# A change to a kernel

A Trainium2 kernel in raw Bass. Each change is traced through the code before it is run; then its result is given, and at the end why.

## The inputs

The reference program's inputs, by name, type and shape:

~~~text
x: float32 [128, 64, 384]
adj: int32 [128, 64, 64]
L0_gnn_W1: float32 [384, 384]
L0_gnn_b1: float32 [384]
L0_gnn_W2: float32 [384, 384]
L0_gnn_b2: float32 [384]
L0_gnn_W3: float32 [384, 384]
L0_gnn_b3: float32 [384]
L0_gnn_W4: float32 [384, 384]
L0_gnn_b4: float32 [384]
L1_gnn_E: float32 [80, 128]
L1_gnn_Wadj: float32 [384, 384]
L1_gnn_badj: float32 [384]
L1_gnn_Wrev: float32 [384, 384]
L1_gnn_brev: float32 [384]
L1_gnn_Wself: float32 [384, 384]
L1_gnn_bself: float32 [384]
L1_gnn_Wr: float32 [384, 128]
L1_gnn_br: float32 [384]
L1_gnn_Wrr: float32 [384, 128]
L1_gnn_brr: float32 [384]
~~~

## The kernel

This version passes the check below. Parts that the changes do not touch are left out, as marked.

~~~python
from contextlib import ExitStack
import concourse.bass as bass
from concourse import mybir
F32 = mybir.dt.float32
F32R = mybir.dt.float32r
F16 = mybir.dt.float16
I32 = mybir.dt.int32
ALU = mybir.AluOpType
ACT = mybir.ActivationFunctionType
AX = mybir.AxisListType
P = 128
GRAPHS, N, D = 128, 64, 384
TILES = 4
W = TILES * P
ST = GRAPHS * N // W
C = D // P
R = 128
REL, REL_REV = 1, 41
EPS = 1e-5
H_SCALE = 64.0
F_SCALE = 1024.0
ATT_SCALE = 1.0 / (28.0 * H_SCALE * H_SCALE)
BIG = 1e9 / ATT_SCALE
LO = 32
J_YZ = 0
J_T = (6, 7, 13)
J_X1 = (8, 9, 11, 12)
J_ADJT = 10
J_ATT = 13
J_AGG = (14, 15, 16, 20, 21, 22)
J_H2T = 17
J_SELF, J_ADJ, J_REV = (25, 26, 29, 34), (23, 27, 30, 35), (24, 28, 31, 39)
J_FT, J_AT = 32, 33
J_HT = 36
N_SELF, N_ADJ, N_REV = (3, 4, 7, 10), (1, 5, 8, 11), (2, 6, 9, 12)
class Turn:
    def __init__(self, it, u):
        self.it, self.u = it, u
    def plus(self, n):
        return Turn(self.it, self.u + n)
    @property
    def par(self):
        return self.u % 2
    @property
    def index(self):
        return self.it * 2 + self.u
    def count(self, per, k):
        return self.it * (2 * per) + (self.u * per + k)
    def dma(self, per, k):
        return (self.it + self.u // 2) * (16 * per) + 16 * k
def wait(eng, sem, value):
    if isinstance(value, int) and value <= 0:
        return
    eng.wait_ge(sem, value)
def build(nc, x, adj, w0, b0, E, w1, b1, Wr, br, Wrr, brr, out):
# ... lines 56 to 60 left out
    with ExitStack() as ctx:
        def sb(name, shape, dt=F32):
            return ctx.enter_context(nc.sbuf_tensor(name, shape, dt))
        def sem(name):
            return ctx.enter_context(nc.semaphore(name))
        bank = [ctx.enter_context(nc.psum_tensor(f"bank{i}", [P, 512], F32)) for i in range(8)]
        def ps(job, n=512):
            return bank[job % 8][:, 0:n]
        names = ("G", "W34T", "W3T", "WadjT", "WrevT", "WselfT")
# ... lines 70 to 78 left out
        bias0 = sb("bias0", [P, D])
        b4bc = sb("b4bc", [P, D])
        rows = sb("rows", [64, D])
        rows_b = sb("rows_b", [64, D])
        rows_r = sb("rows_r", [64, D], F32R)
        rank = sb("rank", [64, D], F32R)
        id32 = sb("id32", [P, P])
        id16 = sb("id16", [P, P], F16)
        minus_half = sb("minus_half", [P, TILES])
        xin = sb("xin", [P, 2, TILES, D])
        x1 = sb("x1", [P, 2, TILES, D])
        h = sb("h", [P, TILES, D])
        h_hi = sb("h_hi", [P, 2, TILES, D], F16)
        h_lo = sb("h_lo", [P, 2, TILES, D], F16)
        h2_hi = sb("h2_hi", [P, TILES, D], F16)
        h2_lo = sb("h2_lo", [P, TILES, D], F16)
        hT = sb("hT", [P, C, W])
        hT_hi = sb("hT_hi", [P, C, W], F32R)
        hT_lo = sb("hT_lo", [P, C, W], F32R)
        tT = sb("tT", [P, C, W])
        yz_hi = sb("yz_hi", [P, C, TILES, 2 * P], F32R)
        yz_lo = sb("yz_lo", [P, C, TILES, 2 * P], F32R)
        st6 = sb("st6", [P, 2, TILES, 6])
        mv = sb("mv", [P, 2, TILES, 2])
        ve = sb("ve", [P, 2, TILES])
        rstd = sb("rstd", [P, 2, TILES])
# ... lines 105 to 110 left out
        adj_b = sb("adj_b", [P, 2, TILES, 2 * P], F16)
# ... lines 112 to 128 left out
        zm = sb("zm", [P, TILES, N])
        fsum = sb("fsum", [P, TILES])
        frec = sb("frec", [P, TILES])
        Fn = sb("Fn", [P, TILES, P])
        An = sb("An", [P, TILES, P])
        AT = sb("AT", [P, TILES, P])
        fa_hi = sb("fa_hi", [P, TILES, 2 * P], F16)
        fa_lo = sb("fa_lo", [P, TILES, 2 * P], F16)
        def staged(flat, k):
            return flat[:, k * C * D:(k + 1) * C * D].rearrange("p (c d) -> p c d", c=C)
# ... lines 139 to 150 left out
        ident_ready, consts_ready, zeros_ready = sem("ident_ready"), sem("consts_ready"), sem("zeros_ready")
        prep_dve, prep_full, prep_hi, prep_lo = sem("prep_dve"), sem("prep_full"), sem("prep_hi"), sem("prep_lo")
        yz_full = sem("yz_full")
        hT_full = sem("hT_full")
# ... lines 155 to 167 left out
        s_tT = sem("s_tT")
        s_h2 = sem("s_h2")
        s_h2_hi = sem("s_h2_hi")
        s_adjT = sem("s_adjT")
        s_drow = sem("s_drow")
        s_h2T_hi = sem("s_h2T_hi")
        s_agg_hi = sem("s_agg_hi")
        s_sc = sem("s_sc")
        s_exp = sem("s_exp")
        s_zexp = sem("s_zexp")
        s_h = sem("s_h")
        s_h_hi = sem("s_h_hi")
        s_fT_hi = sem("s_fT_hi")
        s_AT = sem("s_AT")
        s_af_hi = sem("s_af_hi")
        v_yz_lo = sem("v_yz_lo")
        v_hT_lo = sem("v_hT_lo")
        v_x1 = sem("v_x1")
        v_st = sem("v_st")
        v_mv = sem("v_mv")
        v_ve = sem("v_ve")
        v_nmr = sem("v_nmr")
        v_h2_lo = sem("v_h2_lo")
        v_h2T_lo = sem("v_h2T_lo")
        v_agg_lo = sem("v_agg_lo")
# ... lines 193 to 209 left out
        g_h_lo = sem("g_h_lo")
        g_hT = sem("g_hT")
        FULL = {"G": 1, "W4T": 4, "b1W2": 7, "bias": 8, "W34T": 9, "W3T": 12, "WrT": 15, "WrrT": 16,
                "WadjT": 17, "WrevT": 20, "rows": 23, "WselfT": 24}
        PREP_BANK = {"G": (0, 1, 2), "W4T": (3, 6, 7), "b1W2": (4,), "bias": (4,), "W34T": (0, 1, 3),
                     "W3T": (2, 5, 6), "WrT": (7,), "WrrT": (4,), "WadjT": (0, 1, 3), "rows": (5,),
                     "WrevT": (2, 6, 7), "WselfT": (3, 4, 5)}
        def prep_bank(name, c=0, n=D):
            return bank[PREP_BANK[name][c]][:, 0:n]
        block = ctx.enter_context(nc.Block())
        def turns(eng, body, last):
            body(Turn(0, 0))
            body(Turn(0, 1))
            with eng.Fori(1, ST // 2 - 1) as it:
                body(Turn(it, 0))
                body(Turn(it, 1))
            body(Turn(ST // 2 - 1, 0))
            last(Turn(ST // 2 - 1, 1))
        def is_last(t, ahead):
            return isinstance(t.it, int) and t.index + ahead >= ST
        @block.sync
        def _(sp):
            def load(t):
                sp.dma_start(xin[:, t.par], x_v[t.index]).then_inc(x_in[t.par], 16)
            def load_adj(t):
                sp.dma_start(adj_i[:, t.par], adj_v[t.index]).then_inc(adj_in[t.par], 16)
            def row(v):
                return v.rearrange("(a d) -> a d", a=1)
            def natural(w):
                return w.rearrange("(c p) d -> p c d", p=P)
            for c in range(C):
                for to, w in ((W1n, W1), (W2n, W2)):
                    sp.dma_start(to[:, c], w[c * P:(c + 1) * P]).then_inc(w12_in[c], 16)
            load(Turn(0, 0))
            sp.dma_start(W4n, natural(W4)).then_inc(w_in["W4"], 16)
# ... lines 245 to 247 left out
            for to, v in ((b1c, b0[0]), (b3c, b0[2])):
                sp.dma_start(to[:], v.rearrange("(c p) -> p c", p=P), allow_slow_non_contiguous=True).then_inc(c_in, 16)
            for to, v in ((bias0, b0[2]), (b4bc, b0[3])):
                sp.dma_start(to[:], row(v).broadcast_to([P, D])).then_inc(c_in, 16)
            sp.dma_start(W3n[:], natural(W3)).then_inc(w_in["W3"], 16)
            load_adj(Turn(0, 0))
            load_adj(Turn(0, 1))
            for k, w in enumerate((Wr, Wrr)):
                sp.dma_start(WrN[:, k], w.rearrange("(c p) r -> p c r", p=P)).then_inc(r_in, 16)
            sp.wait_ge(consts_ready, 3)
            for part in (0, LO):
                for k, v in enumerate((br, brr, b1[0], b1[1], b1[2])):
# ... lines 260 to 268 left out
            def turn(t):
                if not is_last(t, 2):
                    sp.wait_ge(g_xb, t.count(4, 4))
                    load(t.plus(2))
                    sp.wait_ge(v_adj, t.count(7, 7))
                    load_adj(t.plus(2))
                for i in range(TILES):
                    wait(sp, v_out, t.count(4, i + 1))
                    sp.dma_start(out_v[t.index][:, i], x1[:, t.par, i]).then_inc(out_sent[t.par], 16)
            turns(sp, turn, turn)
            for par in range(2):
                sp.wait_ge(out_sent[par], 16 * TILES * ST // 2)
        @block.gpsimd
        def _(pool):
            nc.gpsimd.memset(id32[:], 0.0).then_inc(zeros_ready, 1)
            nc.gpsimd.memset(id16[:], 0.0).then_inc(zeros_ready, 1)
            pool.wait_ge(zeros_ready, 2)
            for m in (id32, id16):
                nc.gpsimd.affine_select(out=m[:], in_=m[:], compare_op=ALU.not_equal, fill=1.0, base=0,
                                        pattern=[[-1, P]], channel_multiplier=1).then_inc(ident_ready, 1)
            nc.gpsimd.memset(minus_half[:], -0.5).then_inc(consts_ready, 1)
            nc.gpsimd.memset(relL[:], 0.0).then_inc(consts_ready, 1)
            nc.gpsimd.memset(rows_b[:], 0.0).then_inc(consts_ready, 1)
            for m in (adj_b, Fn, An):
                nc.gpsimd.memset(m[:], 0.0).then_inc(consts_ready, 1)
            nc.gpsimd.memset(dcol[:], 0.0).then_inc(consts_ready, 1)
            pool.wait_ge(consts_ready, 7)
            nc.gpsimd.memset(dcol[:, :, 0:2, 4], 1.0).then_inc(consts_ready, 1)
            def rstd_of(t, ready, signal, ln, part):
                pool.wait_ge(*ready)
                nc.gpsimd.tensor_tensor(rstd[:, ln, part], ve[:, ln, part], minus_half[:, part],
                                        ALU.pow).then_inc(signal, 1)
            def norm0(t):
                wait(pool, s_h_hi, t.count(4, 0))
                rstd_of(t, (v_ve0, t.count(1, 1)), g_rstd0, 0, slice(0, TILES))
                wait(pool, yz_full, t.count(6, -6))
                for i in range(TILES):
                    pool.wait_ge(s_h_hi, t.count(4, i + 1))
                    nc.gpsimd.tensor_tensor(h_lo[:, t.par, i], h[:, i], h_hi[:, t.par, i],
                                            ALU.subtract).then_inc(g_h_lo, 1)
            def add_bias(t):
                wait(pool, out_sent[t.par], t.dma(4, 0))
                pool.wait_ge(x_in[t.par], t.dma(1, 1))
                for i in range(TILES):
                    nc.gpsimd.tensor_tensor(x1[:, t.par, i], xin[:, t.par, i], bias0[:], ALU.add).then_inc(g_xb, 1)
            def join_hT(t):
                for c in range(C):
                    pool.wait_ge(v_hT_lo, t.count(3, c + 1))
                    wait(pool, att_full, t.count(1, 0))
                    nc.gpsimd.tensor_tensor(hT[:, c], hT_hi[:, c].bitcast(F32), hT_lo[:, c].bitcast(F32),
                                            ALU.add).then_inc(g_hT, 1)
            def turn(t):
                if not is_last(t, 1):
                    join_hT(t.plus(1))
                    add_bias(t.plus(1))
                for i in range(TILES):
                    rstd_of(t, (v_ve, t.count(4, i + 1)), g_rstd, 1, slice(i, i + 1))
                if not is_last(t, 2):
                    norm0(t.plus(2))
            pool.wait_ge(consts_ready, 1)
            norm0(Turn(0, 0))
            join_hT(Turn(0, 0))
            norm0(Turn(0, 1))
            pool.wait_ge(prep_full, FULL["rows"])
            pool.wait_ge(prep_dve, 9)
            add_bias(Turn(0, 0))
            turns(pool, turn, turn)
        @block.scalar
        def _(act):
            def norm0(t):
                act.wait_ge(x_in[t.par], t.dma(1, 1))
                act.wait_ge(v_nmr0, t.count(1, 1))
                wait(act, v_h2_lo, t.count(4, -4))
                wait(act, g_h_lo, t.count(4, 0))
                for i in range(TILES):
                    nc.scalar.activation(h[:, i], xin[:, t.par, i], ACT.Relu, bias=nmr[:, 0, i:i + 1],
                                         scale=rstd[:, 0, i:i + 1]).then_inc(s_h, 1)
                for i in range(TILES):
                    act.wait_ge(s_h, t.count(4, i + 1))
                    nc.scalar.activation(h_hi[:, t.par, i], h[:, i], ACT.Copy).then_inc(s_h_hi, 1)
            def copy_hT(t):
                for c in range(C):
                    act.wait_ge(hT_full, t.count(3, c + 1))
                    nc.scalar.activation(hT_hi[:, c], ps(J_HT + c), ACT.Copy).then_inc(s_hT_hi, 1)
            def copy_tT(t, c):
                act.wait_ge(t_full, t.count(3, c + 1))
                nc.scalar.activation(tT[:, c], ps(J_T[c]), ACT.Identity,
                                     bias=tb[:, c:c + 1]).then_inc(s_tT, 1)
            def copy_adjT(t):
                act.wait_ge(v_dcol, t.count(11, 1))
                nc.scalar.activation(adj_b[:, t.par, :, 0:P],
                                     bank[J_ADJT % 8][:].bitcast(F16)[:, 0:W].rearrange("p (t i) -> p t i", t=TILES),
                                     ACT.Copy).then_inc(s_adjT, 1)
            def copy_drow(t):
                act.wait_ge(drow_full, t.count(1, 1))
                nc.scalar.activation(drow[:, t.par], bank[J_ADJT % 8][0:64].bitcast(F16)[:, W:2 * W],
                                     ACT.Copy).then_inc(s_drow, 1)
            def norm1(t, i):
                act.wait_ge(v_nmr, t.count(4, i + 1))
                if i == 0 and not is_last(t, 1):
                    wait(act, g_h_lo, t.plus(1).count(4, 4))
                nc.scalar.activation(h[:, i], x1[:, t.par, i], ACT.Relu, bias=nmr[:, 1, i:i + 1],
                                     scale=rstd[:, 1, i:i + 1]).then_inc(s_h2, 1)
                act.wait_ge(s_h2, t.count(4, i + 1))
                nc.scalar.activation(h2_hi[:, i], h[:, i], ACT.Copy).then_inc(s_h2_hi, 1)
            def copy_scores(t):
                act.wait_ge(att_full, t.count(1, 1))
                for g in range(2):
                    r = slice(g * N, (g + 1) * N)
                    last = nc.scalar.activation(sc[r], bank[J_ATT % 8][r].rearrange("p (t j) -> p t j", t=TILES)[:, :, r],
                                                ACT.Copy)
                last.then_inc(s_sc, 1)
            def exp_scores(t):
                act.wait_ge(v_a, t.count(3, 3))
                nc.scalar.activation(e[:], a[:], ACT.Exp, scale=ATT_SCALE).then_inc(s_exp, 1)
            def exp_fusion(t):
                act.wait_ge(v_f, t.count(8, 5))
                nc.scalar.activation(zx[:], z[:], ACT.Exp).then_inc(s_zexp, 1)
            def copy_fT(t):
                act.wait_ge(fT_full, t.count(1, 1))
                nc.scalar.activation(fa_hi[:, :, 0:P], ps(J_FT).rearrange("p (t i) -> p t i", t=TILES),
                                     ACT.Copy, scale=F_SCALE).then_inc(s_fT_hi, 1)
                act.wait_ge(aT_full, t.count(1, 1))
                nc.scalar.activation(AT[:], ps(J_AT).rearrange("p (t i) -> p t i", t=TILES),
                                     ACT.Copy).then_inc(s_AT, 1)
            def copy_af(t):
                act.wait_ge(af_full, t.count(1, 1))
                nc.scalar.activation(fa_hi[:, :, P:2 * P], ps(J_AT).rearrange("p (t i) -> p t i", t=TILES),
                                     ACT.Copy, scale=F_SCALE).then_inc(s_af_hi, 1)
            def pair(job):
                return bank[job % 8][:].rearrange("p (t i) -> p t i", t=2)
            def turn(t):
                n = t.plus(1)
                more = not is_last(t, 1)
                for k in range(2 * C):
                    act.wait_ge(yz_full, t.count(6, k + 1))
                    nc.scalar.activation(yz_hi[:, k // 2, 2 * (k % 2):2 * (k % 2) + 2], pair(J_YZ + k), ACT.Copy,
                                         scale=1.0 / (H_SCALE * F_SCALE)).then_inc(s_yz_hi, 1)
                if more:
                    copy_tT(n, 0)
                    copy_tT(n, 1)
                norm1(t, 0)
                norm1(t, 1)
                if more:
                    copy_adjT(n)
                norm1(t, 2)
                if more:
                    copy_drow(n)
                    copy_tT(n, 2)
                norm1(t, 3)
                def copy_agg(k):
                    act.wait_ge(agg_full, t.count(6, k + 1))
                    nc.scalar.activation(yz_hi[:, k % C, 2 * (k // C):2 * (k // C) + 2], pair(J_AGG[k]),
                                         ACT.Copy).then_inc(s_agg_hi, 1)
                for k in range(C):
                    copy_agg(k)
                if more:
                    copy_scores(n)
                for c in range(C):
                    act.wait_ge(h2T_full, t.count(3, c + 1))
                    nc.scalar.activation(hT_hi[:, c], ps(J_H2T + c), ACT.Copy).then_inc(s_h2T_hi, 1)
                for k in range(C, 2 * C):
                    copy_agg(k)
                if more:
                    exp_scores(n)
                    exp_fusion(n)
                if not is_last(t, 2):
                    norm0(t.plus(2))
                if more:
                    copy_fT(n)
                    copy_af(n)
                if not is_last(t, 2):
                    copy_hT(t.plus(2))
            def copy_weight(name, chunks=range(C)):
                for c in chunks:
                    act.wait_ge(prep_full, FULL[name] + c)
                    nc.scalar.activation(w_hi[name][:, c], prep_bank(name, c), ACT.Copy).then_inc(prep_hi, 1)
            first = Turn(0, 0)
            copy_weight("G")
            norm0(first)
            copy_hT(first)
            act.wait_ge(prep_dve, 4)
            for c in range(C):
                copy_tT(first, c)
            norm0(Turn(0, 1))
            copy_adjT(first)
            copy_scores(first)
            copy_drow(first)
            copy_weight("W34T", (0,))
            exp_scores(first)
            copy_weight("W34T", (1,))
            exp_fusion(first)
            copy_weight("W34T", (2,))
            copy_weight("W3T")
            copy_weight("WadjT")
            copy_weight("WrevT")
            copy_fT(first)
            copy_weight("WselfT")
            copy_af(first)
            copy_hT(Turn(0, 1))
            turns(act, turn, turn)
        @block.vector
        def _(dve):
            def norm0_stats(t):
                dve.wait_ge(x_in[t.par], t.dma(1, 1))
                for i in range(TILES):
                    nc.vector.bn_stats(st6[:, 0, i], xin[:, t.par, i]).then_inc(v_st0, 1)
                dve.wait_ge(v_st0, t.count(4, 4))
                nc.vector.memset(spacer[:], 0.0)
                for i in range(TILES):
                    nc.vector.bn_aggr(mv[:, 0, i], st6[:, 0, i]).then_inc(v_mv0, 1)
                dve.wait_ge(v_mv0, t.count(4, 4))
                wait(dve, g_rstd0, t.count(1, 0))
                nc.vector.tensor_scalar(ve[:, 0], mv[:, 0, :, 1], EPS, H_SCALE ** -2, ALU.add,
                                        ALU.mult).then_inc(v_ve0, 1)
            def norm0_shift(t):
                dve.wait_ge(g_rstd0, t.count(1, 1))
                wait(dve, s_h, t.count(4, 0))
                nc.vector.scalar_tensor_tensor(out=nmr[:, 0], in0=mv[:, 0, :, 0], scalar=-1.0, in1=rstd[:, 0],
                                               op0=ALU.mult, op1=ALU.mult).then_inc(v_nmr0, 1)
            def split_hT(t, c):
                dve.wait_ge(s_hT_hi, t.count(3, c + 1))
                nc.vector.tensor_tensor(hT_lo[:, c], ps(J_HT + c), hT_hi[:, c].bitcast(F32),
                                        ALU.subtract).then_inc(v_hT_lo, 1)
            def masks(t):
                adj_f = mask[:, 0:TILES]
                dve.wait_ge(adj_in[t.par], t.dma(1, 1))
                nc.vector.tensor_copy(adj_f, adj_i[:, t.par]).then_inc(v_adj, 1)
                dve.wait_ge(v_adj, t.count(7, 1))
                nc.vector.tensor_scalar(mask[:, TILES:], adj_f, -1.0, 1.0, ALU.mult, ALU.add).then_inc(v_adj, 1)
                nc.vector.tensor_scalar(neg[:, 0:TILES], adj_f, -1.0, BIG, ALU.add, ALU.mult).then_inc(v_adj, 1)
                nc.vector.tensor_scalar(neg[:, TILES:], adj_f, -BIG, None, ALU.mult).then_inc(v_adj, 1)
                nc.vector.tensor_reduce(deg[:, 0], adj_f, AX.X, ALU.add).then_inc(v_adj, 1)
                if isinstance(t.it, int) and t.index == 0:
                    dve.wait_ge(consts_ready, 8)
                for g in range(2):
                    r = slice(g * N, (g + 1) * N)
                    nc.vector.tensor_copy(adj_b[r, t.par, :, P + g * N:P + (g + 1) * N],
                                          mask[r, 0:TILES]).then_inc(v_adj, 1)
            def degrees(t):
                def done(k):
                    dve.wait_ge(v_dcol, t.count(11, k))
                adjT = bank[J_ADJT % 8][:].bitcast(F16)[:, 0:W].rearrange("p (t i) -> p t i", t=TILES)
                dve.wait_ge(adjT_full, t.count(1, 1))
                dve.wait_ge(v_adj, t.count(7, 7))
                nc.vector.tensor_reduce(deg[:, 1], adjT, AX.X, ALU.add).then_inc(v_dcol, 1)
                done(1)
                nc.vector.tensor_scalar(ind[:], deg[:], 1.0, None, ALU.min).then_inc(v_dcol, 1)
                nc.vector.tensor_scalar(degc[:], deg[:], 1.0, None, ALU.max).then_inc(v_dcol, 1)
                done(3)
                nc.vector.tensor_scalar(noedge[:], ind[:, 0], -1.0, 1.0, ALU.mult, ALU.add).then_inc(v_dcol, 1)
                nc.vector.reciprocal(rdeg[:], degc[:]).then_inc(v_dcol, 1)
                for half in range(2):
# ... lines 522 to 525 left out
                done(5)
                nc.vector.tensor_scalar(rdeg_h[:, t.par], rdeg[:], 1.0 / H_SCALE, None, ALU.mult).then_inc(v_dcol, 1)
                nc.vector.tensor_tensor(edges[:], mask[:, 0:TILES],
                                        noedge[:].unsqueeze(2).broadcast_to([P, TILES, N]),
                                        ALU.add).then_inc(v_dcol, 1)
            def residual0(t, i):
# ... lines 532 to 541 left out
                nc.vector.tensor_scalar(ve[:, 1, i:i + 1], mv[:, 1, i, 1:2], EPS, H_SCALE ** -2, ALU.add,
                                        ALU.mult).then_inc(v_ve, 1)
            def norm1_shift(t, i):
                dve.wait_ge(g_rstd, t.count(4, i + 1))
                nc.vector.scalar_tensor_tensor(out=nmr[:, 1, i:i + 1], in0=mv[:, 1, i, 0:1], scalar=-1.0,
                                               in1=rstd[:, 1, i:i + 1], op0=ALU.mult, op1=ALU.mult).then_inc(v_nmr, 1)
            def split_h2(t, i):
                dve.wait_ge(s_h2_hi, t.count(4, i + 1))
                nc.vector.tensor_tensor(h2_lo[:, i], h[:, i], h2_hi[:, i], ALU.subtract).then_inc(v_h2_lo, 1)
            def shift_scores(t):
                dve.wait_ge(s_sc, t.count(1, 1))
                nc.vector.tensor_tensor(a[:].rearrange("p (m t) j -> p m t j", m=2),
                                        sc[:].unsqueeze(1).broadcast_to([P, 2, TILES, N]),
                                        mask[:].rearrange("p (m t) j -> p m t j", m=2), ALU.mult).then_inc(v_a, 1)
                dve.wait_ge(v_a, t.count(3, 1))
                nc.vector.tensor_tensor(a[:], a[:], neg[:], ALU.add).then_inc(v_a, 1)
                dve.wait_ge(v_a, t.count(3, 2))
                nc.vector.tensor_reduce(amax[:], a[:], AX.X, ALU.max).then_inc(v_f, 1)
                dve.wait_ge(v_f, t.count(8, 1))
                nc.vector.tensor_tensor(a[:], a[:], amax[:].unsqueeze(2).broadcast_to([P, 2 * TILES, N]),
                                        ALU.subtract).then_inc(v_a, 1)
            def weights(t):
                dve.wait_ge(s_exp, t.count(1, 1))
# ... lines 565 to 567 left out
                dve.wait_ge(v_f, t.count(8, 3))
                nc.vector.tensor_tensor(rsd[:], rsum[:, 0:TILES], rdeg[:, 0], ALU.mult).then_inc(v_f, 1)
                dve.wait_ge(v_f, t.count(8, 4))
                nc.vector.tensor_tensor(z[:], e[:, 0:TILES], rsd[:].unsqueeze(2).broadcast_to([P, TILES, N]),
                                        ALU.mult).then_inc(v_f, 1)
                for g in range(2):
                    r = slice(g * N, (g + 1) * N)
                    last = nc.vector.tensor_tensor(An[r, :, r], e[r, TILES:],
                                                   rsum[r, TILES:].unsqueeze(2).broadcast_to([N, TILES, N]),
                                                   ALU.mult)
                last.then_inc(v_An, 1)
            def fusion(t):
                dve.wait_ge(s_zexp, t.count(1, 1))
                nc.vector.tensor_tensor(zm[:], zx[:], edges[:], ALU.mult).then_inc(v_f, 1)
                dve.wait_ge(v_f, t.count(8, 6))
                nc.vector.tensor_reduce(fsum[:], zm[:], AX.X, ALU.add).then_inc(v_f, 1)
                dve.wait_ge(v_f, t.count(8, 7))
                nc.vector.reciprocal(frec[:], fsum[:]).then_inc(v_f, 1)
                dve.wait_ge(v_f, t.count(8, 8))
                for g in range(2):
                    r = slice(g * N, (g + 1) * N)
                    last = nc.vector.tensor_tensor(Fn[r, :, r], zm[r],
                                                   frec[r].unsqueeze(2).broadcast_to([N, TILES, N]), ALU.mult)
                last.then_inc(v_Fn, 1)
            def split_fa(t, job, hi_ready, part, signal):
                dve.wait_ge(hi_ready, t.count(1, 1))
                nc.vector.scalar_tensor_tensor(out=fa_lo[:, :, part], in0=ps(job).rearrange("p (t i) -> p t i", t=TILES),
                                               scalar=F_SCALE, in1=fa_hi[:, :, part], op0=ALU.mult,
                                               op1=ALU.subtract).then_inc(signal, 1)
            def result(t, i):
                result_self(t, i)
                result_adj(t, i)
                result_rev(t, i)
            def result_self(t, i):
                y = x1[:, t.par, i]
                dve.wait_ge(out_full, t.count(12, N_SELF[i]))
                nc.vector.scalar_tensor_tensor(out=y, in0=ps(J_SELF[i], D), scalar=1.0 / H_SCALE, in1=y,
                                               op0=ALU.mult, op1=ALU.add).then_inc(v_out_step, 1)
            def result_adj(t, i):
                y = x1[:, t.par, i]
                dve.wait_ge(out_full, t.count(12, N_ADJ[i]))
                dve.wait_ge(v_out_step, t.count(8, 2 * i + 1))
                nc.vector.scalar_tensor_tensor(out=y, in0=ps(J_ADJ[i], D), scalar=rdeg_h[:, t.par, 0, i:i + 1], in1=y,
                                               op0=ALU.mult, op1=ALU.add).then_inc(v_out_step, 1)
            def result_rev(t, i):
                y = x1[:, t.par, i]
                dve.wait_ge(out_full, t.count(12, N_REV[i]))
                dve.wait_ge(v_out_step, t.count(8, 2 * i + 2))
                nc.vector.scalar_tensor_tensor(out=y, in0=ps(J_REV[i], D), scalar=rdeg_h[:, t.par, 1, i:i + 1], in1=y,
                                               op0=ALU.mult, op1=ALU.add).then_inc(v_out, 1)
            def split_yz(t, k):
                dve.wait_ge(s_yz_hi, t.count(6, k + 1))
                part = slice(2 * (k % 2), 2 * (k % 2) + 2)
                nc.vector.scalar_tensor_tensor(out=yz_lo[:, k // 2, part],
                                               in0=bank[(J_YZ + k) % 8][:].rearrange("p (t i) -> p t i", t=2),
                                               scalar=1.0 / (H_SCALE * F_SCALE), in1=yz_hi[:, k // 2, part].bitcast(F32),
                                               op0=ALU.mult, op1=ALU.subtract).then_inc(v_yz_lo, 1)
            def split_agg(t, k):
                dve.wait_ge(s_agg_hi, t.count(6, k + 1))
                part = slice(2 * (k // C), 2 * (k // C) + 2)
                nc.vector.tensor_tensor(yz_lo[:, k % C, part], bank[J_AGG[k] % 8][:].rearrange("p (t i) -> p t i", t=2),
                                        yz_hi[:, k % C, part].bitcast(F32), ALU.subtract).then_inc(v_agg_lo, 1)
            def split_h2T(t, c):
                dve.wait_ge(s_h2T_hi, t.count(3, c + 1))
                nc.vector.tensor_tensor(hT_lo[:, c], ps(J_H2T + c), hT_hi[:, c].bitcast(F32),
                                        ALU.subtract).then_inc(v_h2T_lo, 1)
            def turn(t):
                n, m = t.plus(1), t.plus(2)
                more, more2 = not is_last(t, 1), not is_last(t, 2)
                for k in range(2 * C):
                    split_yz(t, k)
                if more:
                    masks(n)
                if more2:
                    norm0_stats(m)
                residual0(t, 0)
                norm1_shift(t, 0)
                residual0(t, 1)
                split_h2(t, 0)
                norm1_shift(t, 1)
                if more:
                    degrees(n)
                split_h2(t, 1)
                residual0(t, 2)
                norm1_shift(t, 2)
                residual0(t, 3)
                split_h2(t, 2)
                norm1_shift(t, 3)
                split_h2(t, 3)
                for k in range(C):
                    split_agg(t, k)
                for c in range(C):
                    split_h2T(t, c)
                for k in range(C, 2 * C):
                    split_agg(t, k)
                if more:
                    shift_scores(n)
                if more:
                    weights(n)
                result(t, 0)
                if more:
                    fusion(n)
                if more2:
                    norm0_shift(m)
                result(t, 1)
                result(t, 2)
                if more:
                    split_fa(n, J_FT, s_fT_hi, slice(0, P), v_fT_lo)
                result_self(t, 3)
                result_adj(t, 3)
                if more:
                    split_fa(n, J_AT, s_af_hi, slice(P, 2 * P), v_af_lo)
                if more2:
                    split_hT(m, 0)
                result_rev(t, 3)
                if more2:
                    split_hT(m, 1)
                    split_hT(m, 2)
            def split_weight(name, chunks=range(C)):
                for c in chunks:
                    dve.wait_ge(prep_hi, names.index(name) * C + c + 1)
                    nc.vector.tensor_tensor(w_lo[name][:, c], prep_bank(name, c), w_hi[name][:, c].bitcast(F32),
                                            ALU.subtract).then_inc(prep_lo, 1)
            first = Turn(0, 0)
            norm0_stats(first)
            norm0_shift(first)
            split_weight("G")
            for c in range(C):
                dve.wait_ge(prep_full, FULL["W4T"] + c)
                nc.vector.tensor_copy(W4T[:, c], prep_bank("W4T", c)).then_inc(prep_dve, 1)
            dve.wait_ge(prep_full, FULL["b1W2"])
            nc.vector.tensor_scalar(tb[:], prep_bank("b1W2", n=C), H_SCALE, None, ALU.mult).then_inc(prep_dve, 1)
            masks(first)
            for c in range(C):
                split_hT(first, c)
            dve.wait_ge(c_in, 16 * 6)
            dve.wait_ge(consts_ready, 8)
            nc.vector.tensor_copy(b3m[:], b3c[:].unsqueeze(2).broadcast_to([P, C, P])).then_inc(prep_dve, 1)
            for k in range(2):
                nc.vector.tensor_copy(relL[:, k, k:k + LO + 1:LO],
                                      relE[:, k:k + 1].broadcast_to([P, 2])).then_inc(prep_dve, 1)
            nc.vector.tensor_tensor(bias0[:], bias0[:], b4bc[:], ALU.add).then_inc(prep_dve, 1)
            norm0_stats(Turn(0, 1))
            norm0_shift(Turn(0, 1))
            degrees(first)
            dve.wait_ge(prep_full, FULL["bias"])
            dve.wait_ge(prep_dve, 8)
            nc.vector.tensor_tensor(bias0[:], prep_bank("bias"), bias0[:], ALU.add).then_inc(prep_dve, 1)
            shift_scores(first)
# ... lines 717 to 735 left out
            dve.wait_ge(prep_dve, 12)
            nc.vector.tensor_scalar(rows[:], rows[:], H_SCALE, None, ALU.mult).then_inc(prep_dve, 1)
            dve.wait_ge(prep_dve, 13)
            nc.vector.tensor_copy(rows_r[:], rows[:]).then_inc(prep_dve, 1)
            nc.vector.tensor_copy(rank[0:LO], rows[0:LO]).then_inc(prep_dve, 1)
            dve.wait_ge(prep_dve, 14)
            nc.vector.tensor_tensor(rank[LO:64], rows[LO:64], rows_r[LO:64].bitcast(F32),
                                    ALU.subtract).then_inc(prep_dve, 1)
            turns(dve, turn, turn)
        @block.tensor
        def _(pe):
            def chunk(c):
                return slice(c * P, (c + 1) * P)
            def group(to, products):
                for k, (lhsT, rhs) in enumerate(products):
                    last = nc.tensor.matmul(to, lhsT, rhs, start=(k == 0), stop=(k == len(products) - 1))
                return last
            def three(l_hi, l_lo, r_hi, r_lo):
                return [(l_hi, r_hi), (l_hi, r_lo), (l_lo, r_hi)]
            def hT_job(t):
                pe.wait_ge(s_h, t.count(4, 4))
                for c in range(C):
                    for i in range(TILES):
                        last = nc.tensor.transpose(ps(J_HT + c)[:, chunk(i)], h[:, i, chunk(c)], id32[:])
                    last.then_inc(hT_full, 1)
            def t_job(t, c):
                if c == 0:
                    pe.wait_ge(v_hT_lo, t.count(3, 3))
                g = [three(w_hi["G"][:, d, chunk(c)], w_lo["G"][:, d, chunk(c)], hT_hi[:, d], hT_lo[:, d])
                     for d in range(C)]
                group(ps(J_T[c]), sum(g, [])).then_inc(t_full, 1)
            def adjT_job(t):
                pe.wait_ge(v_adj, t.count(7, 7))
                to = bank[J_ADJT % 8][:].bitcast(F16)
                for i in range(TILES):
                    last = nc.tensor.transpose(to[:, chunk(i)], adj_b[:, t.par, i, P:2 * P], id16[:])
                last.then_inc(adjT_full, 1)
            def drow_job(t):
                pe.wait_ge(v_dcol, t.count(11, 11))
                pe.wait_ge(s_adjT, t.count(1, 1))
                to = bank[J_ADJT % 8][:].bitcast(F16)
                for i in range(TILES):
                    last = nc.tensor.transpose(to[:, W + i * P:W + (i + 1) * P],
                                               dcol[:, i].rearrange("p a b -> p (a b)"), id16[:])
                last.then_inc(drow_full, 1)
            def att_job(t):
                pe.wait_ge(s_tT, t.count(3, 3))
                pe.wait_ge(g_hT, t.count(3, 3))
                for i in range(TILES):
                    last = group(ps(J_ATT)[:, chunk(i)], [(tT[:, c, chunk(i)], hT[:, c, chunk(i)]) for c in range(C)])
                last.then_inc(att_full, 1)
            def fT_job(t):
                pe.wait_ge(v_Fn, t.count(1, 1))
                for i in range(TILES):
                    last = nc.tensor.transpose(ps(J_FT)[:, chunk(i)], Fn[:, i], id32[:])
                last.then_inc(fT_full, 1)
                for i in range(TILES):
                    last = nc.tensor.transpose(ps(J_AT)[:, chunk(i)], An[:, i], id32[:])
                last.then_inc(aT_full, 1)
            def af_job(t):
                pe.wait_ge(s_AT, t.count(1, 1))
                for i in range(TILES):
                    last = group(ps(J_AT)[:, chunk(i)], [(Fn[:, i], AT[:, i])])
                last.then_inc(af_full, 1)
            def x1_job(t, i):
                y, zz = slice(0, P), slice(P, 2 * P)
                g = [three(yz_hi[:, c, i, part], yz_lo[:, c, i, part], w_hi[w][:, c], w_lo[w][:, c])
                     for w, part in (("W3T", y), ("W34T", zz)) for c in range(C)]
                group(ps(J_X1[i], D), sum(g, [])).then_inc(x1_full, 1)
            def self_job(t, i):
                g = [three(hT_hi[:, c, chunk(i)], hT_lo[:, c, chunk(i)], w_hi["WselfT"][:, c], w_lo["WselfT"][:, c])
                     for c in range(C)]
                group(ps(J_SELF[i], D), sum(g, [(drow[:, t.par, chunk(i)], rank[:])])).then_inc(out_full, 1)
            def neighbours_job(i, job, part, w):
                g = [three(yz_hi[:, c, i, part], yz_lo[:, c, i, part], w_hi[w][:, c], w_lo[w][:, c]) for c in range(C)]
                group(ps(job, D), sum(g, [])).then_inc(out_full, 1)
            def adj_job(i):
                neighbours_job(i, J_ADJ[i], slice(0, P), "WadjT")
            def rev_job(i):
                neighbours_job(i, J_REV[i], slice(P, 2 * P), "WrevT")
            def yz_job(t, k):
                for half in range(2):
                    i, c = 2 * (k % 2) + half, k // 2
                    last = group(ps(J_YZ + k)[:, half * 2 * P:(half + 1) * 2 * P],
                                 three(h_hi[:, t.par, i, chunk(c)], h_lo[:, t.par, i, chunk(c)],
                                       fa_hi[:, i], fa_lo[:, i]))
                last.then_inc(yz_full, 1)
            def agg_job(t, k):
                for half in range(2):
                    i, c = 2 * (k // C) + half, k % C
                    last = group(ps(J_AGG[k])[:, half * 2 * P:(half + 1) * 2 * P],
                                 [(h2_hi[:, i, chunk(c)], adj_b[:, t.par, i]),
                                  (h2_lo[:, i, chunk(c)], adj_b[:, t.par, i])])
                last.then_inc(agg_full, 1)
            def turn(t):
                n, m = t.plus(1), t.plus(2)
                more, more2 = not is_last(t, 1), not is_last(t, 2)
                pe.wait_ge(v_fT_lo, t.count(1, 1))
                pe.wait_ge(v_af_lo, t.count(1, 1))
                pe.wait_ge(g_h_lo, t.count(4, 4))
                for k in range(2 * C):
                    if k == 2:
                        wait(pe, v_out, t.count(4, 0))
                    if k >= 4 and more:
                        pe.wait_ge(v_hT_lo, n.count(3, k - 3))
                    yz_job(t, k)
                if more:
                    t_job(n, 0)
                    t_job(n, 1)
                pe.wait_ge(v_yz_lo, t.count(6, 6))
                x1_job(t, 0)
                x1_job(t, 1)
# ... lines 848 to 903 left out
            def transposed(name, natural_w):
                for c in range(C):
                    for o in range(C):
                        last = nc.tensor.transpose(prep_bank(name, c)[:, chunk(o)], natural_w[:, o, chunk(c)], id32[:])
                    last.then_inc(prep_full, 1)
            def W34_job(c):
                group(prep_bank("W34T", c), [(W3n[:, o, chunk(c)], W4T[:, o]) for o in range(C)]).then_inc(prep_full, 1)
            first = Turn(0, 0)
            for o in range(C):
# ... lines 913 to 932 left out
            pe.wait_ge(prep_dve, 5)
            group(prep_bank("bias"), [(b3m[:, o], W4T[:, o]) for o in range(C)]).then_inc(prep_full, 1)
            att_job(first)
            drow_job(first)
            pe.wait_ge(w_in["W3"], 16)
            for c in range(C):
                group(prep_bank("W34T", c), [(W3n[:, o, chunk(c)], W4T[:, o]) for o in range(C)]).then_inc(prep_full, 1)
            pe.wait_ge(s_drow, 1)
            pe.wait_ge(s_sc, 1)
# ... lines 942 to 965 left out
INPUTS = ("x", "adj", "L0_gnn_W1", "L0_gnn_b1", "L0_gnn_W2", "L0_gnn_b2", "L0_gnn_W3", "L0_gnn_b3", "L0_gnn_W4",
          "L0_gnn_b4", "L1_gnn_E", "L1_gnn_Wadj", "L1_gnn_badj", "L1_gnn_Wrev", "L1_gnn_brev", "L1_gnn_Wself",
          "L1_gnn_bself", "L1_gnn_Wr", "L1_gnn_br", "L1_gnn_Wrr", "L1_gnn_brr")
def kernel(**inputs):
# ... lines 970 to 974 left out
    for name in INPUTS:
        v = np.ascontiguousarray(inputs[name])
        arrays[f"in_{name}"] = v
        d[name] = nc.dram_tensor(f"in_{name}", v.shape, mybir.dt.from_np(v.dtype), kind="ExternalInput").ap()
    out = nc.dram_tensor("out", (GRAPHS, N, D), F32, kind="ExternalOutput").ap()
# ... lines 980 to 987 left out
~~~

## The check

Each version is built for the chip and then run in the instruction-level simulator with its race detector on. The run must end, and the outputs must be finite and agree with the reference within bounds. A version can fail by a data race, a semaphore race, a deadlock, NaN or inf, wrong values, a read of memory that it has not written, or a refusal by the build. The simulator fills memory that was never written with NaN and refuses most reads of bytes that still belong to an earlier tile.

## Change 1, to the kernel above

~~~diff
--- before.py
+++ after.py
@@ -88,8 +88,7 @@
         xin = sb("xin", [P, 2, TILES, D])
         x1 = sb("x1", [P, 2, TILES, D])
         h = sb("h", [P, TILES, D])
-        h_hi = sb("h_hi", [P, 2, TILES, D], F16)
-        h_lo = sb("h_lo", [P, 2, TILES, D], F16)
+        h_parts = sb("h_parts", [P, 2, TILES, 2, D], F16)
         h2_hi = sb("h2_hi", [P, TILES, D], F16)
         h2_lo = sb("h2_lo", [P, TILES, D], F16)
         hT = sb("hT", [P, C, W])
@@ -225,6 +224,10 @@
                 body(Turn(it, 1))
             body(Turn(ST // 2 - 1, 0))
             last(Turn(ST // 2 - 1, 1))
+        def graph(g):
+            return slice(g * N, (g + 1) * N)
+        def pair_and_graph(k):
+            return slice(k // 2 * 2, k // 2 * 2 + 2), k % 2
         def is_last(t, ahead):
             return isinstance(t.it, int) and t.index + ahead >= ST
         @block.sync
@@ -289,10 +292,10 @@
             nc.gpsimd.memset(minus_half[:], -0.5).then_inc(consts_ready, 1)
             nc.gpsimd.memset(relL[:], 0.0).then_inc(consts_ready, 1)
             nc.gpsimd.memset(rows_b[:], 0.0).then_inc(consts_ready, 1)
-            for m in (adj_b, Fn, An):
+            for m in (adj_b, An):
                 nc.gpsimd.memset(m[:], 0.0).then_inc(consts_ready, 1)
             nc.gpsimd.memset(dcol[:], 0.0).then_inc(consts_ready, 1)
-            pool.wait_ge(consts_ready, 7)
+            pool.wait_ge(consts_ready, 6)
             nc.gpsimd.memset(dcol[:, :, 0:2, 4], 1.0).then_inc(consts_ready, 1)
             def rstd_of(t, ready, signal, ln, part):
                 pool.wait_ge(*ready)
@@ -302,10 +305,11 @@
                 wait(pool, s_h_hi, t.count(4, 0))
                 rstd_of(t, (v_ve0, t.count(1, 1)), g_rstd0, 0, slice(0, TILES))
                 wait(pool, yz_full, t.count(6, -6))
-                for i in range(TILES):
-                    pool.wait_ge(s_h_hi, t.count(4, i + 1))
-                    nc.gpsimd.tensor_tensor(h_lo[:, t.par, i], h[:, i], h_hi[:, t.par, i],
-                                            ALU.subtract).then_inc(g_h_lo, 1)
+                for k in range(4):
+                    tiles, g = pair_and_graph(k)
+                    pool.wait_ge(s_h_hi, t.count(4, k + 1))
+                    nc.gpsimd.tensor_tensor(h_parts[graph(1 - g), t.par, tiles, g], h[graph(g), tiles],
+                                            h_parts[graph(g), t.par, tiles, g], ALU.subtract).then_inc(g_h_lo, 1)
             def add_bias(t):
                 wait(pool, out_sent[t.par], t.dma(4, 0))
                 pool.wait_ge(x_in[t.par], t.dma(1, 1))
@@ -343,9 +347,11 @@
                 for i in range(TILES):
                     nc.scalar.activation(h[:, i], xin[:, t.par, i], ACT.Relu, bias=nmr[:, 0, i:i + 1],
                                          scale=rstd[:, 0, i:i + 1]).then_inc(s_h, 1)
-                for i in range(TILES):
-                    act.wait_ge(s_h, t.count(4, i + 1))
-                    nc.scalar.activation(h_hi[:, t.par, i], h[:, i], ACT.Copy).then_inc(s_h_hi, 1)
+                for k in range(4):
+                    tiles, g = pair_and_graph(k)
+                    act.wait_ge(s_h, t.count(4, tiles.stop))
+                    nc.scalar.activation(h_parts[graph(g), t.par, tiles, g], h[graph(g), tiles],
+                                         ACT.Copy).then_inc(s_h_hi, 1)
             def copy_hT(t):
                 for c in range(C):
                     act.wait_ge(hT_full, t.count(3, c + 1))
@@ -500,7 +506,7 @@
                 nc.vector.tensor_scalar(neg[:, TILES:], adj_f, -BIG, None, ALU.mult).then_inc(v_adj, 1)
                 nc.vector.tensor_reduce(deg[:, 0], adj_f, AX.X, ALU.add).then_inc(v_adj, 1)
                 if isinstance(t.it, int) and t.index == 0:
-                    dve.wait_ge(consts_ready, 8)
+                    dve.wait_ge(consts_ready, 7)
                 for g in range(2):
                     r = slice(g * N, (g + 1) * N)
                     nc.vector.tensor_copy(adj_b[r, t.par, :, P + g * N:P + (g + 1) * N],
@@ -584,10 +590,9 @@
                 dve.wait_ge(v_f, t.count(8, 7))
                 nc.vector.reciprocal(frec[:], fsum[:]).then_inc(v_f, 1)
                 dve.wait_ge(v_f, t.count(8, 8))
-                for g in range(2):
-                    r = slice(g * N, (g + 1) * N)
-                    last = nc.vector.tensor_tensor(Fn[r, :, r], zm[r],
-                                                   frec[r].unsqueeze(2).broadcast_to([N, TILES, N]), ALU.mult)
+                for half in range(2):
+                    last = nc.vector.tensor_tensor(Fn[:, :, half * N:(half + 1) * N], zm[:],
+                                                   frec[:].unsqueeze(2).broadcast_to([P, TILES, N]), ALU.mult)
                 last.then_inc(v_Fn, 1)
             def split_fa(t, job, hi_ready, part, signal):
                 dve.wait_ge(hi_ready, t.count(1, 1))
@@ -701,7 +706,7 @@
             for c in range(C):
                 split_hT(first, c)
             dve.wait_ge(c_in, 16 * 6)
-            dve.wait_ge(consts_ready, 8)
+            dve.wait_ge(consts_ready, 7)
             nc.vector.tensor_copy(b3m[:], b3c[:].unsqueeze(2).broadcast_to([P, C, P])).then_inc(prep_dve, 1)
             for k in range(2):
                 nc.vector.tensor_copy(relL[:, k, k:k + LO + 1:LO],
@@ -816,9 +821,12 @@
             def yz_job(t, k):
                 for half in range(2):
                     i, c = 2 * (k % 2) + half, k // 2
-                    last = group(ps(J_YZ + k)[:, half * 2 * P:(half + 1) * 2 * P],
-                                 three(h_hi[:, t.par, i, chunk(c)], h_lo[:, t.par, i, chunk(c)],
-                                       fa_hi[:, i], fa_lo[:, i]))
+                    to, hi, lo = (v.rearrange("p (m t) -> p m t", m=2) for v in (
+                        ps(J_YZ + k)[:, half * 2 * P:(half + 1) * 2 * P], fa_hi[:, i], fa_lo[:, i]))
+                    for g in range(2):
+                        r = graph(g)
+                        last = group(to[:, :, r], [(h_parts[:, t.par, i, g, chunk(c)], hi[:, :, r]),
+                                                   (h_parts[r, t.par, i, g, chunk(c)], lo[r, :, r])])
                 last.then_inc(yz_full, 1)
             def agg_job(t, k):
                 for half in range(2):
~~~

### Trace

1. The hunks, in order.
- Allocation: `h_hi` and `h_lo` become one `h_parts` of shape [P, 2, TILES, 2, D] in F16. The bytes are the same: 2·4·2·384·2 = 12288 per partition.
- Helpers: `graph(g)` gives partitions 64g to 64g+63. `pair_and_graph(k)` gives a tile pair and a graph.
- Pool setup: the `Fn` memset goes, and the `consts_ready` wait drops from 7 to 6.
- Pool `norm0`: the low part is written to `h_parts[graph(1 - g), ...]` from inputs on `graph(g)`. It touches `s_h_hi` and `g_h_lo`.
- ScalarE `norm0`: the high part is written to `h_parts[graph(g), par, tiles, g]`. It touches `s_h` and `s_h_hi`.
- `masks` and the VectorE prologue: the `consts_ready` waits drop from 8 to 7.
- `fusion`: `Fn` is filled in both column halves on all 128 partitions.
- `yz_job`: two groups per half into banks 0 to 5, one K=128 matmul and one K=64 matmul each.

2. `consts_ready`. The increments are now `minus_half` 1, `relL` 2, `rows_b` 3, `adj_b` 4, `An` 5, `dcol` 6, and the `dcol` ones 7. The Pool wait for 6 and the VectorE waits for 7 match. The sync wait for 3 and the Pool wait for 1 name memsets that did not move. Lines 717 to 735 and other prologue parts are left out, so a wait for 8 there cannot be checked.

3. Is `Fn` read unwritten? `fusion` writes columns 0:64 and 64:128 on all partitions, shapes [128, 4, 64] throughout. `fT_job` waits `v_Fn` at `t.count(1, 1)`, raised by the second write, as the old loop did. Every byte is written before the transpose.

4. The arithmetic of `Fn`. Now Fn[p, j] = F[p, j mod 64]. The transpose gives FT[j, p] = F[p, j mod 64], so columns of graph g hold F_g transposed, repeated in both partition halves. `af_job` computes out[j, q] = sum over p of Fn[p, j]·AT[p, q]. `An` is still block diagonal by its memset, so only p in the graph of q contributes, and the result is again repeated in both halves. Both halves of `fa_hi` and `fa_lo` therefore carry, in the columns of graph g, that graph's matrix twice.

5. The arithmetic of `yz_job`. For g=0, slot 0 of `h_parts` holds hi of graph 0 on partitions 0–63 and lo of graph 0 on partitions 64–127. The K=128 matmul with `hi[:, :, r]` yields h_hi·fa_hi + h_lo·fa_hi. The second, on partitions r, yields h_hi·fa_lo. For g=1 the halves swap. These are the three products of `three`. The output `to[:, :, r]` is [128, 2, 64], 128 columns, matching the rhs. Values agree.

6. Written-bits. The groups in one bank run one after another on disjoint columns; each `start=True` clears bits only of finished groups. No accumulation is lost.

7. Semaphores of `norm0`. k=0..3 gives (tiles 0:2, g 0), (0:2, 1), (2:4, 0), (2:4, 1). ScalarE waits `s_h` at 2, 2, 4, 4 on turn 0 and 6, 6, 8, 8 on turn 1. Pool waits `s_h_hi` at 1 to 4, each naming the copy whose hi it reads. Four increments per turn remain on `s_h_hi` and `g_h_lo`, so `pe.wait_ge(g_h_lo, t.count(4, 4))` covers all four quarters of `h_parts`. On the last turn, index 15, that is 7·8+4+4 = 64. The counts hold.

8. Reuse of `h_parts`. Pool waits `yz_full` at `t.count(6, -6)`: for turn 2 that is 6, the end of turn 0's yz jobs on the same parity. ScalarE runs `norm0(t.plus(2))` after its own waits on `yz_full` up to `t.count(6, 6)`. Both writers follow the readers. ScalarE and Pool write disjoint quarters: partitions g with slot g against partitions 1−g with slot g.

9. The Pool operand. Is an output on partitions 64–127 from inputs on 0–63 allowed? The Trainium skill, "GPSIMD Engine Reference", ties each core to its own 16 partitions for ordinary work, but names no build refusal for a shifted output. The two inputs share a start partition. A refusal is possible, not shown.

10. Row tiles in one bank. The order inside half 0 of job k=0, all into bank 0:
- m1, K=128, rows 0–127, start, columns 0:64 and 128:192.
- m2, K=64, operands at partition 0, row tile (0, 64 rows).
- m3, K=128, start, columns 64:128 and 192:256.
- m4, K=64, operands `h_parts[r, ...]` and `lo[r, :, r]` at partition 64, row tile (64, 64 rows).
Half 1 repeats this in columns 256:512. All write M=128 output partitions, so all four quadrants of bank 0. No wait and no increment stands between them; only the last matmul of the job increments `yz_full`.

11. Does queue order protect these writes? The Trainium skill, "PSUM — Partial Sum Buffer", states that different row tiles may not access one bank at the same time, that software must synchronise them, and that two writes from different row tiles of one tiling mode into one bank and quadrant raise the collision error. m2 and m4 are exactly such a pair: both 64-row tiles, at rows 0 and 64, in bank 0. The old code used K=128 throughout `yz_job`. The `drow` product in `self_job` is a single 64-row tile at partition 0 and had no partner at row 64 in the old code.

12. Does m3 separate them? The Trainium skill, "TensorE: Matmul & The Clock Gate", says matmuls start and end in program order and that the drain of one overlaps the fill of the next. m3 uses the full array and streams 128 columns, so on the chip it may hold m4 back until m2 has drained. No printed line gives that order as a synchronisation: there is no semaphore from m2 to m4. The same pair recurs as m4 against the K=64 matmul of half 1, on every job and every turn.

13. Weighing. Values, coverage and counts close in steps 2 to 8. Open are the shifted Pool output, which would stop the build but rests on no stated refusal, the unseen `consts_ready` waits, and the two row tiles writing one bank with only an intervening full-array matmul between them. The last is present on every schedule from the first `yz_job`, and no semaphore closes it. The forecast is a PSUM bank conflict reported as a data race, with a pass as the next most likely result if the full matmul counts as separation.

Verdict before the run: it fails with a data race (chance of passing: 42 in 100).

### Result

The version failed with a data race.

~~~text
RaceCondition: Serialization hazard (Pool instruction with Q7 core 0 reading SBUF partitions 64-79 then Pool instruction with Q7 core 4 reading SBUF partitions 64-79): the earlier instruction is Pool instruction #21 and engine Pool is only synchronized with Pool instructions through #17 when the current instruction issues; two Q7 cores both reading, or both writing, the same 16 SBUF partitions at the same time can corrupt data and hang the Pool engine (seen on trn2 hardware). Make the Pool engine wait for the earlier instruction's completion before it issues the current one.
Earlier instruction:
I-272 :  PL TensorTensor wait:S[s_h_hi]>=4 out=[dt.float16@h_parts_set+1920:[[6144, 64], [768, 2], [1, 384]]] in=[dt.float32@h_set+99072:[[1536, 64], [1, 768]], dt.float16@h_parts_set+395136:[[6144, 64], [768, 2], [1, 384]]] op=AluOpType.subtract  update:S[g_h_lo]++1
Current instruction:
I-274 :  PL TensorTensor wait:S[v_hT_lo]>=1 out=[dt.float32@hT_set:[[1536, 128], [1, 512]]] in=[dt.float32@hT_hi_set:[[1536, 128], [1, 512]], dt.float32@hT_lo_set:[[1536, 128], [1, 512]]] op=AluOpType.add  update:S[g_hT]++1
~~~

## Trying a fix

The message sets Pool instruction #21 against the first add of `join_hT`, I-274. I-272 waits `s_h_hi` at 4 and writes `h_parts` at offset 1920 = (2·2+1)·384, so it is k=3 of `norm0(Turn(0, 0))`. Its inputs start at partition 64 (395136 = 64·6144 + 1920), so Q7 core 0 reads 64-79. The add reads all 128 partitions, where core 4 reads 64-79. It waits only for `v_hT_lo` at 1, which does not depend on `g_h_lo`. The change to `h[graph(g), tiles]` inputs set this off; outputs on `graph(1 - g)` have the same slip for k=0 and 2. A repair can make Pool wait for its four subtractions before any full-partition instruction. The end of `norm0` covers every caller: `join_hT`, `add_bias`, the next `rstd_of`.

~~~diff
--- before.py
+++ after.py
@@ -311,4 +311,5 @@
                     nc.gpsimd.tensor_tensor(h_parts[graph(1 - g), t.par, tiles, g], h[graph(g), tiles],
                                             h_parts[graph(g), t.par, tiles, g], ALU.subtract).then_inc(g_h_lo, 1)
+                pool.wait_ge(g_h_lo, t.count(4, 4))
             def add_bias(t):
                 wait(pool, out_sent[t.par], t.dma(4, 0))
~~~

Each `norm0` raises `g_h_lo` four times, so `t.count(4, 4)` is reached by work Pool has already issued and cannot deadlock. Entry is ordered too: `s_h_hi` follows `v_nmr0`, which follows `g_rstd0`. Among the four subtractions cores 0 to 3 take disjoint blocks. No count or space changes. The remaining risk is a fault hidden so far: the 64-row matmuls of `yz_job` sharing a bank, or a left-out `consts_ready` wait. A pass is more likely. Chance of passing: 82 in 100.

The patched version failed with a data race.

~~~text
PsumBankConflict: PSUM bank conflict (core 0): PE WRITE(bank0) and the earlier PE WRITE(bank0) both use PSUM bank 0, partitions 0-31, and nothing orders them: the earlier instruction is PE instruction #168 and engine PE is only synchronized with PE instructions through #154. PSUM collision: two Tensor Engine matmuls from different row tiles (stationary operands at SBUF partitions 0 and 64, tiling mode 64x128) write the same PSUM bank quadrant (partitions 0-127 and 0-127) without ordering. The PE array runs different row tiles of one tiling mode concurrently; on trn2 this is NRT error 1004 (PSUM_COLLISION) at 4 or more fp32 columns per matmul and silently wrong sums at 1-2 columns. Order the two with a semaphore wait, or put them on different banks. (neuron-cc's scheduler fences such pairs, in a pass concourse does not run; Tile serializes the accesses to each PSUM bank.)
[cut]
~~~

### A second try, on top of the first

The Pool message is gone and another fault, named in step 11, now shows. Two PE writes to bank 0 come from row tiles at partitions 0 and 64 in mode 64x128; the earlier is #168, while PE is synchronized only through #154. The message is cut after that, so the later one's text is not shown. Among the printed lines only `yz_job` fits: `(h_parts[r, ...], lo[r, :, r])` has 64 rows, at partition 0 for g=0 and 64 for g=1, and `yz_job(t, 0)` puts both into bank 0; the full matmul between them does not count as order. A repair has to remove the pair in all six jobs. `fa_lo` carries each graph's matrix in both partition halves, so the second product can span 128 rows and needs no semaphore; it adds only the small low-by-low term.

~~~diff
--- before.py
+++ after.py
@@ -828,5 +828,5 @@
                         r = graph(g)
                         last = group(to[:, :, r], [(h_parts[:, t.par, i, g, chunk(c)], hi[:, :, r]),
-                                                   (h_parts[r, t.par, i, g, chunk(c)], lo[r, :, r])])
+                                                   (h_parts[:, t.par, i, g, chunk(c)], lo[:, :, r])])
                 last.then_inc(yz_full, 1)
             def agg_job(t, k):
~~~

Every matmul of `yz_job` then uses all 128 rows, so no two row tiles remain there. All four quarters of `h_parts` and both halves of `fa_lo` are written before `g_h_lo` and `v_fT_lo`, `v_af_lo` let PE start. The sum gains h_lo·fa_lo, a part of the exact product, so the values should stay within bounds. Counts and space are unchanged. What could still fail is a later turn not yet reached, or a left-out line. Chance of passing: 88 in 100.

The patched version passed the check.

The run shows both reported faults gone: neither message returned, and the outputs stayed within bounds with the h_lo·fa_lo term added. The patched version was not run on a chip. The patch cures both faults. In the first try, `join_hT`, `add_bias` and the next `rstd_of` are not callers of `norm0`; they are what Pool runs after it. In the second try, removing the pair was not the only repair: the message also allows a semaphore wait or different banks. The wait gives up the overlap of the last subtraction with the next Pool instruction, and the 64-row second product becomes a 128-row one. No run tested the 128-row product without the Pool wait.

## Why change 1 failed

Two Q7 cores must not both read, or both write, one 16-partition group unordered, even in different tensors; the first message gives this rule and tells of corruption and hangs on trn2 hardware. Before the change every subtraction started at partition 0. Different row tiles of one tiling mode also need order within a bank quadrant, by the second message; `yz_job` then used 128 rows throughout. A chip could return error 1004.

The trace in hindsight. The trace forecast a data race, and its deciding steps 11 and 13 named a real fault, but a second one: the Pool pair stands ahead of it in the prologue and was reported first. With the Pool wait in place the bank conflict of step 11 was reported, which also settles the question of step 12: the full-array matmul between the two row tiles does not count as order for the check. Whether it keeps them apart on a chip was not run. Step 9 found the shifted operand but asked only about a refusal and did not look at `join_hT`. The tie of each core to its own 16 partitions, which it took from the page, does not hold for a shifted operand: the cores are counted from the operand's start partition, so core k handles partitions start+16k to start+16k+15. The refusal that steps 9 and 13 left open did not come: the kernel built and reached the simulator. The counts of steps 1, 2, 7 and 10 recompute correctly (12288, 7, 64, columns 0:64 and 128:192). The `consts_ready` waits that step 2 left open stopped no run.

To carry over. When a Pool instruction has an operand that does not start at partition 0, work out which Q7 core touches each 16-partition group. No other Pool instruction, before or after it, may read a group that it reads, or write a group that it writes, from another core unless a wait or an explicit drain orders the two, whatever tensors they use. The wait may be on the earlier instruction's own semaphore or on one that follows from it through another engine.
